# A change to a kernel

A Trainium2 kernel in Tile for eight cores. Each change is traced through the code before it is run; then its result is given, and at the end why.

## The inputs

From the reference program:

~~~python
kernel_name = 'mk_macaron_d1_jaxref_r8_d4d0e9'
~~~

The reference program's inputs, by name, type and shape, before any split over the cores:

~~~text
L0_attn_hidden_states: bfloat16 [2, 1024, 128]
L0_attn_mu_x: bfloat16 [128]
L0_attn_W_x1: bfloat16 [160, 128]
L0_attn_W_x2: bfloat16 [128, 160]
L0_attn_x_bias: bfloat16 [5, 128]
L0_attn_W_r: bfloat16 [64, 128]
L0_attn_W_k: bfloat16 [64, 128]
L0_attn_W_v: bfloat16 [128, 128]
L0_attn_W_g: bfloat16 [128, 128]
L0_attn_A_w: bfloat16 [64, 128]
L0_attn_B_w: bfloat16 [64, 64]
L0_attn_b_w: bfloat16 [64]
L0_attn_bonus: bfloat16 [4, 16]
L0_attn_gn_weight: bfloat16 [128]
L0_attn_gn_bias: bfloat16 [128]
L0_attn_W_o: bfloat16 [128, 128]
L0_ffn_router_w: bfloat16 [8, 128]
L0_ffn_w1: bfloat16 [8, 512, 128]
L0_ffn_b1: bfloat16 [8, 512]
L0_ffn_w2: bfloat16 [8, 128, 512]
L0_ffn_b2: bfloat16 [8, 128]
~~~

## The kernel

This version passes the check below.

~~~python
import numpy as np
import ml_dtypes
import concourse.bass as bass
from concourse import masks, mybir
BF = mybir.dt.bfloat16
F32 = mybir.dt.float32
ALU = mybir.AluOpType
ACTF = mybir.ActivationFunctionType
PSUM = bass.MemoryType.PSUM
AX = mybir.AxisListType.X
GROUPS = [list(range(8))]
EPS = 1e-5
ONE = 96
def input_shard_spec():
    every = ("core_a", "core_b", "hbm")
    return {
        "L0_attn_hidden_states": ("core_a", ("core_b", "hbm"), None),
        "L0_ffn_w1": (every, None, None),
        "L0_ffn_w2": (every, None, None),
        "L0_ffn_b1": (every, None),
    }
def _constants():
    bf = ml_dtypes.bfloat16
    eye = np.eye(128)
    head = np.arange(128) // 32
    same = (head[:, None] == head[None, :]).astype(np.float64)
    center = eye - same / 32.0
    mean32 = same / 32.0
    vh = np.arange(128) // 64
    hk = (np.arange(128) % 64) // 16
    sel = np.zeros((128, 144))
    sel[np.arange(128), hk * 32 + vh * 16 + 15] = 1.0
    col_h = np.arange(128) // 32
    col_vh = (np.arange(128) % 32) // 16
    bmask = ((hk[:, None] == col_h[None, :]) & (vh[:, None] == col_vh[None, :])).astype(np.float64)
    hsum = (hk[:, None] == col_h[None, :]).astype(np.float64)
    dup = np.zeros((128, 128))
    dup[np.arange(64), np.arange(64)] = 1.0
    dup[np.arange(64), 64 + np.arange(64)] = 1.0
    rest = np.concatenate([center, mean32, bmask, hsum, dup, sel], axis=1)
    prev = np.zeros((8, 8))
    mask = np.zeros((8, 8))
    for r in range(8):
        if r % 4:
            prev[r, r - 1] = 1.0
        for q in range(8):
            mask[r, q] = float(q // 4 == r // 4 and q < r)
    return rest.astype(bf), prev.astype(bf), mask.astype(np.float32)
def kernel(tc, ins, outs):
    nc = tc.nc
    pe, ve, ac, gp, sy = nc.tensor, nc.vector, nc.scalar, nc.gpsimd, nc.sync
    I = {k.replace("L0_", ""): v for k, v in ins.items()}
    rest_np, prev_np, mask_np = _constants()
    rest_d = nc.inline_tensor(rest_np, name="c_rest")
    prev_d = nc.inline_tensor(prev_np, name="c_prev")
    mask_d = nc.inline_tensor(mask_np, name="c_mask")
    pid = sy.partition_id()
    from contextlib import ExitStack
    es = ExitStack()
    with es:
        cp = es.enter_context(tc.tile_pool(name="const", bufs=1))
        wk = es.enter_context(tc.tile_pool(name="work", bufs=2))
        pp = es.enter_context(tc.tile_pool(name="psum", bufs=1, space=PSUM))
        def sb(shape, dt, name):
            return cp.tile(shape, dt, name=name)
        def ps(name, shape, dt, tag, bufs):
            return pp.tile(shape, dt, name=name, tag=tag, bufs=bufs)
        def psA(name, shape=(128, 512), dt=F32):
            return ps(name, list(shape), dt, "A", 3)
        def psB(name, shape=(128, 512), dt=F32):
            return ps(name, list(shape), dt, "B", 2)
        def psC(name, shape=(128, 512), dt=F32):
            return ps(name, list(shape), dt, "C", 2)
        def psD(name, shape=(128, 256), dt=F32):
            return ps(name, list(shape), dt, "D", 1)
        xin = I["attn_hidden_states"]
        x0 = sb([128, 2, 128], BF, "x0")
        ec = sb([128, 256], BF, "ec")
        eye, ctr = ec[:, 0:128], ec[:, 128:256]
        rw = sb([8, 128], BF, "rw")
        w1n = sb([128, 4, 128], BF, "w1n")
        w2n = sb([128, 512], BF, "w2n")
        b1c = sb([128, 4], BF, "b1c")
        b2n = sb([128, 128], BF, "b2n")
        g1p = [sb([128, 2, 128], BF, f"g1p{q}") for q in range(2)]
        wst = sb([128, 4, 2, 128], BF, "wst")
        wall = sb([128, 4, 8, 256], BF, "wall")
        dmy = sb([128, 512], BF, "dmy")
        ve.memset(dmy[:], 0.0)
        gp.memset(b2n[:], 0.0)
        sy.dma_start(out=w1n[:], in_=I["ffn_w1"][0].rearrange("(p q) c -> p q c", q=4))
        sy.dma_start(out=w2n[:], in_=I["ffn_w2"][0])
        sy.dma_start(out=b1c[:], in_=I["ffn_b1"][0:1, :].rearrange("o (p q) -> (o p) q", q=4))
        sy.dma_start(out=x0[:].rearrange("p j c -> p (j c)"), in_=xin[0, :, :].rearrange("(p j) c -> p (j c)", j=2))
        sy.dma_start(out=rw[:], in_=I["ffn_router_w"][:, :])
        ac.preload_act_table_set("natural_log_exp_and_others")
        rest = sb([128, 784], BF, "rest")
        center = rest[:, 0:128]
        mean32 = rest[:, 128:256]
        bmask = rest[:, 256:384]
        hsum = rest[:, 384:512]
        dup = rest[0:64, 512:640]
        def sel(j):
            return rest[:, 640 + 15 - j:640 + 15 - j + 128]
        wx1a = sb([128, 128], BF, "wx1a")
        wx1b = sb([32, 128], BF, "wx1b")
        wx2 = sb([128, 160], BF, "wx2")
        wr = sb([64, 128], BF, "wr")
        wkk = sb([64, 128], BF, "wkk")
        wv = sb([128, 128], BF, "wv")
        wg = sb([128, 128], BF, "wg")
        aw = sb([64, 128], BF, "aw")
        bw = sb([64, 64], BF, "bw")
        wo = sb([128, 128], BF, "wo")
        vrow = sb([8, 128], BF, "vrow")
        brow = sb([2, 64], BF, "brow")
        prevsel = sb([8, 1], BF, "prevsel")
        rmask = sb([128, 8], F32, "rmask")
        sy.dma_start(out=vrow[0:1, :], in_=I["attn_mu_x"][:].unsqueeze(0))
        sy.dma_start(out=rest[:], in_=rest_d[:, :])
        sy.dma_start(out=wv[:], in_=I["attn_W_v"][:, :])
        sy.dma_start(out=vrow[1:6, :], in_=I["attn_x_bias"][:, :])
        sy.dma_start(out=wr[:], in_=I["attn_W_r"][:, :])
        sy.dma_start(out=wkk[:], in_=I["attn_W_k"][:, :])
        sy.dma_start(out=wg[:], in_=I["attn_W_g"][:, :])
        sy.dma_start(out=aw[:], in_=I["attn_A_w"][:, :])
        sy.dma_start(out=bw[:], in_=I["attn_B_w"][:, :])
        sy.dma_start(out=b2n[0:8, :], in_=I["ffn_b2"][:, :])
        sy.dma_start(out=brow[0:1, :], in_=I["attn_b_w"][:].unsqueeze(0))
        sy.dma_start(out=brow[1:2, :], in_=I["attn_bonus"][:, :].rearrange("h k -> (h k)").unsqueeze(0))
        sy.dma_start(out=vrow[6:7, :], in_=I["attn_gn_weight"][:].unsqueeze(0))
        sy.dma_start(out=vrow[7:8, :], in_=I["attn_gn_bias"][:].unsqueeze(0))
        sy.dma_start(out=wo[:], in_=I["attn_W_o"][:, :])
        sy.dma_start(out=prevsel[:], in_=prev_d[bass.ds(pid, 1), :].rearrange("o r -> r o"))
        sy.dma_start(out=rmask[:], in_=mask_d[bass.ds(pid, 1), :].broadcast_to([128, 8]))
        epst = sb([128, 1], F32, "epst")
        ve.memset(epst[:], EPS)
        ones64 = sb([128, 64], F32, "ones64")
        suf = sb([128, 4, 64], F32, "suf")
        pre = sb([128, 4, 64], F32, "pre")
        sstf = sb([128, 1058], BF, "sst")
        sst = sstf[:, 0:1056].rearrange("p (j b) -> p j b", b=66)
        pb = sb([128, 65], F32, "pb")
        dp = sb([128, 16], F32, "dp")
        xna = sb([128, 2, 128], BF, "xna")
        xnc = sb([128, 2, 128], BF, "xnc")
        o128 = sb([128, 128], BF, "o128")
        epsrow = [sb([128, 130], BF, f"epsrow{q}") for q in range(2)]
        halo_all = sb([8, 128], F32, "halo_all")
        recv = sb([128, 8, 16], F32, "recv")
        recvd = sb([128, 8], F32, "recvd")
        def warm(n, cols=512):
            pw_ = psD("p_warm", (128, 512))
            for _ in range(n):
                pe.matmul(pw_[:, 0:cols], dmy[:, 0:128], dmy[:, 0:cols], start=True, stop=True)
        def warmb(n, cols=256):
            if n:
                pw_ = psB("p_warmb")
                for _ in range(n):
                    pe.matmul(pw_[:, 0:cols], dmy[:, 0:128], dmy[:, 0:cols], start=True, stop=True)
        def w1t(e, fc):
            return wall[:, fc, e, 0:128]
        def w2t(e, fc):
            return wall[:, fc, e, 128:256]
        def stats(src, tagn):
            st = wk.tile([128, 2, 6], F32, name="st" + tagn)
            mv = wk.tile([128, 2, 2], F32, name="mv" + tagn)
            rs = wk.tile([128, 2], F32, name="rs" + tagn)
            for j in range(2):
                ve.bn_stats(st[:, j, :], src[:, j * 128:(j + 1) * 128])
            for j in range(2):
                ve.bn_aggr(mv[:, j, :], st[:, j, :])
            ac.activation(rs[:], mv[:, :, 1], ACTF.Ln, bias=epst[:])
            ac.activation(rs[:], rs[:], ACTF.Exp, scale=-0.5)
            return mv, rs
        ET = mybir.EngineType
        every = sb([128, 8, 256], BF, "every")
        cc = es.enter_context(tc.collective(
            replica_groups=GROUPS, sems=9, shared_outs=[wall[:], halo_all[:], recvd[:], recv[:], every[:]]))
        def spread(k, dst, src, repeat="R p f -> S p R f"):
            inc = cc.remote_dma_broadcast_einops(dst, src, remote_sem=cc.sems[k], repeat=repeat)
            cc.wait_inc(cc.sems[k], inc, acquire=[dst])
        with tc.manual_schedule(engines={ET.PE, ET.Activation, ET.DVE, ET.Pool}):
            class FFN:
                def __init__(self, src, srct, tagn, g1):
                    self.src, self.srct, self.t, self.g1 = src, srct, tagn, g1
                    self.ht = {}
                    self.xt = {}
                    self.pr = {}
                    self.xs = None
                    self.banks = {}
                def scale(self, xn):
                    self.xn = xn
                    for j in range(2):
                        ve.tensor_scalar(xn[:, j, :], self.src[:, j * 128:(j + 1) * 128], self.mv[:, j, 0:1],
                                         self.rs[:, j:j + 1], op0=ALU.subtract, op1=ALU.mult)
                    ve.memset(xn[:, :, ONE:ONE + 1], 1.0)
                def logits(self):
                    t = self.t
                    pl = psC("p_l" + t)
                    for j in range(2):
                        pe.matmul(pl[:, j * 8:(j + 1) * 8], self.srct[:, j * 128:(j + 1) * 128], rwt[:], start=True, stop=True)
                    self.lg = pl[:, 0:16].rearrange("p (j e) -> p j e", j=2)
                def top(self, between=None):
                    t, lg = self.t, self.lg
                    self.m8 = m8 = wk.tile([128, 2, 8], F32, name="m8" + t)
                    self.ex = ex = wk.tile([128, 2, 8], F32, name="ex" + t)
                    self.sel2 = sel2 = wk.tile([128, 2, 8], F32, name="sel2" + t)
                    self.selp = selp = wk.tile([128, 2, 8], F32, name="selp" + t)
                    for j in range(2):
                        ve.max(m8[:, j, :], lg[:, j, :])
                    ve.tensor_tensor(ex[:], lg, m8[:, :, 0:1].broadcast_to([128, 2, 8]), ALU.subtract)
                    if between:
                        between()
                def top2(self):
                    lg, m8, sel2, selp = self.lg, self.m8, self.sel2, self.selp
                    ve.tensor_tensor(sel2[:], lg, m8[:, :, 1:2].broadcast_to([128, 2, 8]), ALU.is_ge)
                    ve.tensor_scalar(selp[:], sel2[:], 1e-9, None, op0=ALU.max)
                def exps(self):
                    for j in range(2):
                        ac.activation(self.ex[:, j], self.ex[:, j], ACTF.Exp, scale=self.rs[:, j:j + 1])
                def gates(self, scaled=False):
                    t, ex = self.t, self.ex
                    exp_ = wk.tile([128, 2, 8], F32, name="exp" + t)
                    exs = wk.tile([128, 2, 8], F32, name="exs" + t)
                    dn = wk.tile([128, 2], F32, name="dn" + t)
                    ve.tensor_tensor(exp_[:], ex[:], self.selp[:], ALU.mult)
                    ve.tensor_tensor(exs[:], ex[:], self.sel2[:], ALU.mult)
                    ve.tensor_reduce(dn[:].unsqueeze(2), exp_[:], AX, ALU.add)
                    ve.reciprocal(dn[:], dn[:])
                    self.g2 = g2 = wk.tile([128, 2, 8, 2], BF, name="g2" + t)
                    dr = dn
                    if scaled:
                        dr = wk.tile([128, 2], F32, name="dr" + t)
                        ve.tensor_tensor(dr[:], dn[:], self.rs[:], ALU.mult)
                    ve.tensor_tensor(g2[:], exs[:].unsqueeze(3).broadcast_to([128, 2, 8, 2]),
                                     dr[:].unsqueeze(2).unsqueeze(3).broadcast_to([128, 2, 8, 2]), ALU.mult)
                    gp.tensor_tensor(self.g1[:, :, 0:8], exs[:], dn[:].unsqueeze(2).broadcast_to([128, 2, 8]), ALU.mult)
                def gatest(self):
                    pg = self.pt3[:, 4:6]
                    for j in range(2):
                        pe.transpose(pg[:, j], self.g1[:, j, :], eye)
                    self.gt = wk.tile([128, 2, 128], BF, name="gt" + self.t)
                    ac.copy(self.gt[:], pg)
                def plain(self):
                    pt = psB("p_xp" + self.t, (128, 2, 128), BF)
                    for j in range(2):
                        pe.transpose(pt[:, j, :], self.xn[:, j, :], eye)
                    self.pt = pt
                def plain_copy(self):
                    self.xp = wk.tile([128, 256], BF, name="xp" + self.t)
                    ve.tensor_copy(self.xp[:], self.pt[:].rearrange("c j t -> c (j t)"))
                def gated(self):
                    self.xg = wk.tile([128, 2, 2, 128], BF, name="xg" + self.t)
                    for j in range(2):
                        ve.tensor_tensor(
                            self.xg[:, :, j].rearrange("p e (a d) -> p e a d", d=2),
                            self.xn[:, j, :].rearrange("p (a d) -> p a d", d=2).unsqueeze(1).broadcast_to([128, 2, 64, 2]),
                            self.g2[:, j, 6:8].unsqueeze(2).broadcast_to([128, 2, 64, 2]), ALU.mult)
                def gated_t(self):
                    self.pt3 = psC("p_xg" + self.t, (128, 6, 128), BF)
                    for j in range(2):
                        for e in range(2):
                            pe.transpose(self.pt3[:, e * 2 + j], self.xg[:, e, j, :], eye)
                def gated_copy(self):
                    xt = wk.tile([128, 2, 256], BF, name="xgt" + self.t)
                    ve.tensor_copy(xt[:].rearrange("p e (j t) -> p (e j) t", j=2), self.pt3[:, 0:4])
                    for e in range(2):
                        self.xt[6 + e] = xt[:, e, :]
                def h_mm(self, step, bank, cols=slice(0, 256)):
                    kind, fc, m = step
                    for q in range(2):
                        e = 2 * m + q
                        x = self.xp if kind == "P" else self.xt[e]
                        pe.matmul(bank[q][:, q * 256 + cols.start:q * 256 + cols.stop], w1t(e, fc), x[:, cols], start=True,
                                  stop=True)
                def h_bank(self, on_dve, other=psA):
                    p = psA("p_h" + self.t)
                    return (p, other("p_hs" + self.t) if on_dve == 2 else p)
                def h(self, k, step, on_dve):
                    h = wk.tile([128, 512], BF, name="h" + self.t, bufs=4)
                    half = (slice(0, 256), slice(256, 512))
                    if k in self.banks:
                        ps = self.banks.pop(k)
                    else:
                        ps = self.h_bank(on_dve)
                        self.h_mm(step, ps)
                    p = ps[0]
                    if on_dve == 2:
                        ac.activation(h[:, half[0]], ps[0][:, half[0]], ACTF.Relu)
                        ve.tensor_scalar(h[:, half[1]], ps[1][:, half[1]], 0.0, None, op0=ALU.max)
                    elif on_dve:
                        ve.tensor_scalar(h[:], p[:], 0.0, None, op0=ALU.max)
                    else:
                        ac.activation(h[:], p[:], ACTF.Relu)
                    self.ht[k] = h
                def y(self, k, step, last):
                    kind, fc, m = step
                    h = self.ht.pop(k)
                    for q in range(2):
                        e = 2 * m + q
                        for j in range(2):
                            w = h[:, q * 256 + j * 128:q * 256 + (j + 1) * 128]
                            if kind == "P":
                                if m not in self.ys:
                                    self.ys[m] = self.new_y(m)
                                pe.matmul(self.ys[m][:, q * 256 + j * 128:q * 256 + (j + 1) * 128], w, w2t(e, fc),
                                          start=fc == 0 and q == 0 and j == 0, stop=fc == 3 and q == 1 and j == 1)
                            else:
                                if not self.started:
                                    self.acc = self.new_acc()
                                pe.matmul(self.acc[:, j * 128:(j + 1) * 128], w, w2t(e, fc), start=not self.started,
                                          stop=last and q == 1 and j == 1)
                                self.started = True
                def first(self, order, on_dve):
                    for k in range(2):
                        self.banks[k] = self.h_bank(on_dve[k], psB)
                    for j in range(2):
                        for k in range(2):
                            self.h_mm(order[k], self.banks[k], slice(j * 128, j * 128 + 128))
                def run(self, order, on_dve, lag, before, after, y_first=()):
                    self.started = False
                    for k in range(len(order) + lag):
                        for fn in before.get(k, ()):
                            fn()
                        parts = []
                        if k < len(order):
                            parts.append(lambda: self.h(k, order[k], on_dve[k]))
                        if k >= lag:
                            parts.append(lambda: self.y(k - lag, order[k - lag], k - lag == len(order) - 1))
                        for part in parts[::-1] if k in y_first else parts:
                            part()
                        for fn in after.get(k, ()):
                            fn()
                def gate_plain(self, m):
                    self.pr[m] = pr = wk.tile([128, 2, 2, 128], BF, name="pr" + self.t)
                    for j in range(2):
                        ve.tensor_tensor(pr[:, j].rearrange("p e (a d) -> p e a d", d=2),
                                         self.ys[m][:].rearrange("p (e j a d) -> p j e a d", e=2, j=2, d=2)[:, j],
                                         self.g2[:, j, 2 * m:2 * m + 2].unsqueeze(2).broadcast_to([128, 2, 64, 2]), ALU.mult)
                def pair_sum(self, m, en):
                    self.s_ = wk.tile([128, 256], BF, name="prs" + self.t, bufs=3)
                    pr = self.pr.pop(m)
                    en.tensor_tensor(self.s_[:].rearrange("p (j c) -> p j c", j=2), pr[:, :, 0], pr[:, :, 1], ALU.add)
                def total(self, en, res=None):
                    if res is None and self.xs is None:
                        self.xs = self.s_
                        return
                    xs = wk.tile([128, 256], F32 if res is not None else BF, name="xs" + self.t)
                    en.tensor_tensor(xs[:], self.s_[:], (self.xs or res)[:], ALU.add)
                    self.xs = xs
                def bias2(self):
                    for j in range(2):
                        pe.matmul(self.acc[:, j * 128:(j + 1) * 128], self.gt[:, j, :], b2n[:], start=False, stop=False)
            vec = sb([128, 10], F32, "vec")
            mu_x, gw, gbias, b_w, bonus = vec[:, 0:1], vec[:, 6:7], vec[:, 7:8], vec[:, 8:9], vec[:, 9:10]
            mux = sb([128, 1], F32, "mux")
            omux = sb([128, 1], F32, "omux")
            wx1at = sb([128, 256], BF, "wx1at")
            wx1mt = sb([128, 256], BF, "wx1mt")
            x2a = sb([128, 128], BF, "x2a")
            x2z = sb([128, 5, 128], BF, "x2z")
            w3t = sb([128, 512], BF, "w3t")
            wrt, wkt, wgt, awt = w3t[:, 0:128], w3t[:, 128:256], w3t[:, 256:384], w3t[:, 384:512]
            wo2 = sb([128, 256], BF, "wo2")
            wotc = wo2[:, 128:256]
            bwt = sb([128, 128], BF, "bwt")
            wvct = sb([128, 128], BF, "wvct")
            wvr = sb([128, 16, 2, 4, 16], BF, "wvr")
            d4z = sb([128, 4, 66], F32, "d4z")
            cf = sb([128, 640], BF, "cf")
            halc = sb([128, 128], F32, "halc")
            psr = sb([128, 1], F32, "psr")
            pre_ps = {}
            def prep_early(part):
                if part == 0:
                    p = pre_ps[0] = psD("p_mux", (128, 512))
                    pe.matmul(p[:, 0:1], vrow[0:1, :], eye[0:1, 0:1], start=True, stop=True)
                    pe.matmul(p[:, 128:256], wx1a[:], eye, start=True, stop=True)
                    pe.matmul(p[:, 256:288], wx1b[:], eye[0:32, 0:32], start=True, stop=True)
                    return
                p = pre_ps[1] = psC("p_wx2")
                pe.matmul(p[:, 256:384], wv[:], center, start=True, stop=True)
                pe.matmul(p[:, 0:128], wx2[:, 0:128], eye, start=True, stop=True)
                pe.matmul(p[0:32, 128:256], wx2[:, 128:160], eye, start=True, stop=True)
            def prep_early_copy(part):
                p = pre_ps[1 - part]
                if part == 0:
                    ac.copy(wvct[:], p[:, 256:384])
                    ac.copy(x2a[:], p[:, 0:128])
                    ac.copy(x2z[0:32, 4], p[0:32, 128:256])
                    for n in range(4):
                        r = slice(n * 32, n * 32 + 32)
                        gp.tensor_copy(x2z[r, n], x2a[r, :])
                    wv4 = wvct[:].rearrange("c (h u j) -> c u j h", h=4, u=2)
                    for u in range(2):
                        gp.tensor_copy(wvr[:, :, u], wv4[:, u].unsqueeze(3).broadcast_to([128, 16, 4, 16]))
                    return
                ac.copy(mux[:], p[:, 0:1])
                ac.activation(omux[:], p[:, 0:1], ACTF.Copy, scale=-1.0, bias=1.0)
                ac.mul(wx1mt[:, 0:160], p[:, 128:288], mux[:])
                ac.mul(wx1at[:, 0:160], p[:, 128:288], omux[:])
            def prep_mid():
                p = psA("p_w3")
                pe.matmul(p[:, 0:128], wr[:], dup, start=True, stop=True)
                pe.matmul(p[:, 128:256], wkk[:], dup, start=True, stop=True)
                pe.matmul(p[:, 256:384], wg[:], eye, start=True, stop=True)
                pe.matmul(p[:, 384:448], aw[:], eye[0:64, 0:64], start=True, stop=True)
                pe.matmul(p[:, 448:456], vrow[:], eye[0:8, 0:8], start=True, stop=True)
                for h2 in range(2):
                    pe.matmul(p[h2 * 64:(h2 + 1) * 64, 456:458], brow[:], eye[0:2, 0:2], start=True, stop=True)
                return p
            def prep_late():
                p = psD("p_w4", (128, 512))
                pe.matmul(p[0:64, 0:128], bw[:], dup, start=True, stop=True)
                pe.matmul(p[:, 128:384], wo[:], ec[:], start=True, stop=True)
                return p
            x0f = x0[:].rearrange("p j c -> p (j c)")
            x0t = sb([128, 256], F32, "x0t")
            w1d = sb([128, 4, 128], BF, "w1d")
            rwp = sb([128, 8], BF, "rwp")
            rwt = sb([128, 8], F32, "rwt")
            f1 = FFN(x0f, x0t, "a", g1p[0])
            masks.make_identity(nc, eye)
            gp.dma_start(out=wx1a[:], in_=I["attn_W_x1"][0:128, :])
            gp.dma_start(out=wx1b[:], in_=I["attn_W_x1"][128:160, :])
            gp.dma_start(out=wx2[:], in_=I["attn_W_x2"][:, :])
            gp.memset(o128[:], 1.0 / 128)
            eps_hi = float(ml_dtypes.bfloat16(EPS))
            gp.memset(epsrow[0][:], eps_hi)
            gp.memset(epsrow[1][:], EPS - eps_hi)
            gp.memset(ones64[:], 1.0)
            for q in range(2):
                gp.memset(g1p[q][:], 0.0)
            gp.memset(suf[:, 3, :], 1.0)
            gp.memset(pre[:, 0, :], 1.0)
            gp.memset(sstf[:, 0:1], 0.0)
            gp.memset(pb[:, 0:1], 1.0)
            gp.memset(dp[:, 8:16], 1.0)
            warm(4)
            warm(3, 256)
            ve.tensor_scalar(ctr, eye, -1.0 / 128, None, op0=ALU.add)
            for q in (slice(0, 1), slice(1, 4)):
                n = q.stop - q.start
                ve.tensor_tensor(w1d[:, q], w1n[:, q], w1n[:, q, ONE:ONE + 1].broadcast_to([128, n, 128]), ALU.subtract)
                ve.tensor_copy(w1d[:, q, ONE:ONE + 1], b1c[:, q].unsqueeze(2))
            w2q = w2n[:].rearrange("c (p q) -> c q p", q=4)
            parts = (slice(0, 1), slice(1, 4))
            pwa = [psA("p_wa0", (128, 1, 128), BF), psA("p_wa1", (128, 3, 128), BF)]
            pwb = [psB("p_wb0", (128, 1, 128), BF), psB("p_wb1", (128, 3, 128), BF)]
            st1 = wk.tile([128, 2, 6], F32, name="sta")
            f1.mv = wk.tile([128, 2, 2], F32, name="mva")
            f1.rs = wk.tile([128, 2], F32, name="rsa")
            def wst_mm(part):
                for n, fc in enumerate(range(4)[parts[part]]):
                    pe.transpose(pwa[part][:, n, :], w1d[:, fc, :], eye)
                for n, fc in enumerate(range(4)[parts[part]]):
                    pe.transpose(pwb[part][:, n, :], w2q[:, fc], eye)
            wst_mm(0)
            ve.tensor_copy(wst[:, 0, 0, :], pwa[0][:, 0])
            ac.mul(wst[:, 0, 1, :], pwb[0][:, 0], 0.5)
            ptx = psC("p_x0t", (128, 256), BF)
            for j in range(2):
                pe.transpose(ptx[:, j * 128:(j + 1) * 128], x0[:, j, :], eye)
            ac.copy(x0t[:], ptx[:])
            prw = psC("p_rw", (128, 8), BF)
            pe.transpose(prw[:], rw[:], eye[0:8, 0:8])
            ac.copy(rwp[:], prw[:])
            for j in range(2):
                ve.bn_stats(st1[:, j, :], x0[:, j, :])
            for j in range(2):
                ve.bn_aggr(f1.mv[:, j, :], st1[:, j, :])
            wst_mm(1)
            prw = psC("p_rw2")
            pe.matmul(prw[:, 0:8], ctr, rwp[:], start=True, stop=True)
            ac.copy(rwt[:], prw[:, 0:8])
            ac.activation(f1.rs[:], f1.mv[:, :, 1], ACTF.Ln, bias=epst[:])
            ac.activation(f1.rs[:], f1.rs[:], ACTF.Exp, scale=-0.5)
            ve.tensor_copy(wst[:, 1:4, 0, :], pwa[1][:])
            ve.tensor_scalar(wst[:, 1:4, 1, :], pwb[1][:], 0.5, None, op0=ALU.mult)
            for fc in range(4):
                spread(fc, wall[:, fc], wst[:, fc].rearrange("p a f -> p (a f)"))
            gp.memset(x2z[:], 0.0)
            for w in (wx1at, wx1mt):
                gp.memset(w[:, 160:256], 0.0)
            gp.memset(w3t[:, 448:512], 0.0)
            gp.memset(bwt[64:128], 0.0)
            gp.memset(halc[:], 0.0)
            gp.memset(psr[:], 0.0)
            f1.scale(xna)
            warm(2, 256)
            prep_early(0)
            f1.logits()
            prep_early(1)
            f1.plain()
            warmb(5)
            f1.top(f1.plain_copy)
            f1.top2()
            f1.exps()
            f1.gates()
            f1.new_acc = lambda: psD("p_acc1")
            f1.ys = {0: psB("p_ya0"), 1: psB("p_ya1"), 2: psC("p_ya2")}
            order = ([("P", fc, m) for fc in range(2) for m in range(3)] + [("P", fc, m) for m in range(3) for fc in (2, 3)]
                     + [("G", fc, 3) for fc in range(4)])
            def zeros():
                gp.memset(cf[64:128], 0.0)
                gp.memset(d4z[:], 0.0)
            def half_b2():
                gp.tensor_scalar(b2n[:], b2n[:], 0.5, None, op0=ALU.mult)
            def residual1():
                for j in range(2):
                    pe.matmul(f1.acc[:, j * 128:(j + 1) * 128], eye, x0[:, j, :], start=False, stop=False)
            def gated1():
                f1.gated_t()
                f1.gated_copy()
            f1.run(order, [0, 0, 0, 0, 1, 0, 1, 0, 1, 0, 0, 0, 0, 0, 0, 2], 2,
                   {2: [f1.gated], 5: [gated1], 8: [f1.gatest], 16: [f1.bias2, residual1]},
                   {2: [lambda: prep_early_copy(0)], 6: [lambda: prep_early_copy(1), half_b2, zeros],
                    9: [lambda: f1.gate_plain(0), lambda: f1.pair_sum(0, gp), lambda: f1.total(gp)],
                    11: [lambda: f1.gate_plain(1), lambda: f1.pair_sum(1, gp), lambda: f1.total(gp)],
                    13: [lambda: f1.gate_plain(2), lambda: f1.pair_sum(2, ve)], 15: [lambda: f1.total(ve)]},
                   (3,))
            acc1 = f1.acc
            x1 = sb([128, 256], F32, "x1")
            x1c = sb([128, 2, 128], F32, "x1c")
            x1h = [sb([128, 2, 128], BF, f"x1h{q}") for q in range(2)]
            for j in (1, 0):
                q = slice(j * 128, (j + 1) * 128)
                ve.tensor_tensor(x1[:, q], acc1[:, q], f1.xs[:, q], ALU.add)
            spread(4, halo_all[:], x1[127:128, 128:256], "R p f -> S (R p) f")
            pw3 = prep_mid()
            pw4 = prep_late()
            ac.copy(w3t[:, 0:448], pw3[:, 0:448])
            ac.copy(vec[:], pw3[:, 448:458])
            mv, rs = stats(x1, "b")
            xa = sb([128, 2, 128], BF, "xa")
            warmb(9)
            hst = sb([8, 6], F32, "hst")
            hmv = sb([8, 2], F32, "hmv")
            hrs = sb([8, 1], F32, "hrs")
            hal = sb([128, 1], BF, "hal")
            ve.bn_stats(hst[:], halo_all[:])
            ve.bn_aggr(hmv[:], hst[:])
            gp.tensor_scalar(halc[0:8], halo_all[:], hmv[:, 0:1], None, op0=ALU.subtract)
            for j in range(2):
                ve.tensor_scalar(xa[:, j, :], x1[:, j * 128:(j + 1) * 128], mv[:, j, 0:1], rs[:, j:j + 1],
                                 op0=ALU.subtract, op1=ALU.mult)
            ac.activation(hrs[:], hmv[:, 1:2], ACTF.Ln, bias=epst[0:8])
            ac.activation(hrs[:], hrs[:], ACTF.Exp, scale=-0.5)
            ac.preload_act_table_set("exp_and_others")
            pt = [psC(f"p_xat{j}", (128, 128), BF) for j in range(2)]
            for j in (0, 1):
                pe.transpose(pt[j][:], xa[:, j, :], eye)
            xat = sb([128, 256], BF, "xat")
            ve.tensor_copy(bwt[0:64], pw4[0:64, 0:128])
            for j in range(2):
                ve.tensor_copy(xat[:].rearrange("c (i j b) -> c j i b", i=2, j=2)[:, j], pt[j][:].rearrange("c (b i) -> c i b", i=2))
            gp.tensor_tensor(psr[0:8], prevsel[:], hrs[:], ALU.mult)
            for j in range(2):
                gp.tensor_scalar(x1c[:, j], x1[:, j * 128:(j + 1) * 128], mv[:, j, 0:1], None, op0=ALU.subtract)
            gp.tensor_copy(x1h[0][:], x1c[:])
            gp.tensor_tensor(x1h[1][:], x1c[:], x1h[0][:], ALU.subtract)
            phl = psB("p_halo")
            pe.matmul(phl[:, 0:1], halc[:], psr[:], start=True, stop=True)
            dt_ = sb([128, 256], BF, "dt")
            ve.tensor_copy(hal[:], phl[:, 0:1])
            ve.tensor_copy(wo2[:], pw4[:, 128:384])
            ve.tensor_tensor(dt_[:, 64:256], xat[:, 0:192], xat[:, 64:256], ALU.subtract)
            ve.tensor_tensor(dt_[:, 1:64], xat[:, 192:255], xat[:, 1:64], ALU.subtract)
            ve.tensor_tensor(dt_[:, 0:1], hal[:], xat[:, 0:1], ALU.subtract)
            pz = psA("p_z0")
            pz1 = psA("p_z1")
            for p_, q in ((pz, slice(0, 128)), (pz1, slice(128, 256))):
                pe.matmul(p_[:, 0:256], wx1at[:, q], xat[:], start=True, stop=False)
                pe.matmul(p_[:, 64:256], wx1mt[:, q], xat[:, 0:192], start=False, stop=False)
                pe.matmul(p_[:, 1:64], wx1mt[:, q], xat[:, 192:255], start=False, stop=False)
                pe.matmul(p_[:, 0:1], wx1mt[:, q], hal[:], start=False, stop=True)
            zt0 = sb([128, 256], BF, "zt0")
            zt1 = sb([128, 256], BF, "zt1")
            ac.activation(zt0[:], pz[:, 0:256], ACTF.Tanh)
            ac.activation(zt1[:], pz1[:, 0:256], ACTF.Tanh)
            ms = {n: sb([128, 256], BF, f"m{n}") for n in range(5)}
            pms = {}
            def mu_mm(n, tile_):
                pms[n] = tile_
                pe.matmul(tile_[:, 0:256], x2z[:, n], (zt0 if n < 4 else zt1)[:], start=True, stop=True)
            def m_dve(n):
                ve.scalar_tensor_tensor(ms[n][:], pms[n][:, 0:256], vec[:, 1 + n:2 + n], dt_[:], ALU.add, ALU.mult)
            xv = sb([128, 256], BF, "xv")
            vct = sb([128, 256], BF, "vct")
            lr = sb([128, 256], BF, "lr")
            dec = sb([128, 4, 64], F32, "dec")
            kt = sb([128, 4, 64], BF, "kt")
            qt = sb([128, 4, 64], BF, "qt")
            decf = dec[:].rearrange("p i b -> p (i b)")
            ktf = kt[:].rearrange("p i b -> p (i b)")
            qtf = qt[:].rearrange("p i b -> p (i b)")
            kv = sb([128, 16, 256], BF, "kv")
            vr = sb([128, 16, 256], BF, "vr")
            pvr = {}
            def vr_mm(jj, tile_):
                pvr[jj] = tile_
                for q in range(2):
                    pe.matmul(tile_[:, q * 256:(q + 1) * 256], wvr[:, jj * 2 + q].rearrange("c u h k -> c (u h k)"), xv[:],
                              start=True, stop=True)
            def vr_ev(jj, copy):
                copy(vr[:, jj * 2:jj * 2 + 2, :], pvr[jj][:].rearrange("p (j t) -> p j t", j=2))
            d01 = pre[:, 2, :]
            d23 = suf[:, 1, :]
            d12 = sb([128, 64], F32, "d12")
            d4 = sb([128, 64], F32, "d4")
            k4 = sb([128, 4, 64], BF, "k4")
            q4 = sb([128, 4, 64], BF, "q4")
            qc = sb([128, 4, 64], BF, "qc")
            k4f = k4[:].rearrange("p i b -> p (i b)")
            cu = sb([64, 256], BF, "cu")
            cq = sb([64, 128], F32, "cq")
            cr = sb([64, 64], F32, "cr")
            qh, kh = qtf[0:64], ktf[0:64]
            qs = sb([128, 16, 4, 64], BF, "qs")
            pay = sb([128, 16], F32, "pay")
            coef = sb([128, 8], F32, "coef")
            e2 = sb([128, 14], F32, "e2")
            e4 = sb([128, 12], F32, "e4")
            def kv_mul(en, lo, n):
                en.tensor_tensor(kv[:, lo:lo + n, :], vr[:, lo:lo + n, :], k4f.unsqueeze(1).broadcast_to([128, n, 256]),
                                 ALU.mult)
            pkv = {}
            def kv_sum(g):
                pkv[g] = psB(f"p_kv{g}", (128, 4, 66))
                for i in range(4):
                    pe.matmul(pkv[g][:, :, 0:64], eye, kv[:, g * 4:g * 4 + 4, i * 64:(i + 1) * 64], start=i == 0, stop=False)
                pe.matmul(pkv[g][:, :, 64:66], dmy[:, 0:128], dmy[:, 0:8], start=False, stop=True)
            def scan(g):
                ve.tensor_tensor_scan(sstf[:, 1 + g * 264:265 + g * 264], d4z[:].rearrange("p j b -> p (j b)"),
                                      pkv[g][:].rearrange("p j b -> p (j b)"), 0.0, ALU.mult, ALU.add)
            def qs_mul(g, en):
                st_ = sst[:, g * 4:g * 4 + 4, 0:64]
                en.tensor_tensor(qs[:, g * 4:g * 4 + 4], q4[:].unsqueeze(1).broadcast_to([128, 4, 4, 64]),
                                 st_.unsqueeze(2).broadcast_to([128, 4, 4, 64]), ALU.mult)
            def qs_out(g, start=False):
                for j in range(g * 4, g * 4 + 4):
                    pe.matmul(oc[:], sel(j), qs[:, j].rearrange("p i b -> p (i b)"), start=start and j == g * 4, stop=False)
            HV = (slice(128, 256), slice(0, 128))
            pw = [psD("p_w1a", (128, 512)), psC("p_w1b")]
            for n, hv in enumerate(HV):
                pe.matmul(pw[n][:, 0:128], awt, xat[:, hv], start=True, stop=False)
            pw2 = [psC("p_w2a"), None]
            mu_mm(1, psB("p_mu1"))
            mu_mm(3, psA("p_mu3"))
            mu_mm(2, psB("p_mu2"))
            mu_mm(0, psA("p_mu0"))
            mu_mm(4, psA("p_mu4"))
            for hv in HV:
                ve.scalar_tensor_tensor(ms[1][:, hv], pms[1][:, hv], vec[:, 2:3], dt_[:, hv], ALU.add, ALU.mult)
            m_dve(3)
            ve.tensor_tensor(xv[:], ms[3][:], xat[:], ALU.add)
            m_dve(2)
            for n, hv in enumerate(HV):
                pe.matmul(pw[n][:, 0:128], awt, ms[1][:, hv], start=False, stop=True)
            for n, hv in enumerate(HV):
                ac.activation(lr[:, hv], pw[n][:, 0:128], ACTF.Tanh)
            pe.matmul(pw2[0][:, 0:256], dmy[:, 0:128], dmy[:, 0:256], start=True, stop=True)
            pk = psD("p_k", (128, 512))
            pe.matmul(pk[:, 0:256], wkt, xat[:], start=True, stop=False)
            pw2[1] = psC("p_w2b")
            for n, hv in enumerate(HV):
                pe.matmul(pw2[n][:, 0:128], bwt[:], lr[:, hv], start=True, stop=True)
            vr_mm(0, psB("p_vr0"))
            vr_mm(1, psA("p_vr1"))
            pe.matmul(pk[:, 0:256], wkt, ms[2][:], start=False, stop=True)
            vr_mm(2, psB("p_vr2"))
            m_dve(0)
            vr_mm(3, psA("p_vr3"))
            for n, hv in enumerate(HV):
                ac.activation(decf[:, hv], pw2[n][:, 0:128], ACTF.Exp, bias=b_w)
            for hv in HV:
                ac.activation(decf[:, hv], decf[:, hv], ACTF.Exp, scale=-1.0)
            ve.tensor_tensor(d23, dec[:, 2, :], dec[:, 3, :], ALU.mult)
            gp.tensor_copy(suf[:, 2, :], dec[:, 3, :])
            ve.tensor_tensor(suf[:, 0, :], d23, dec[:, 1, :], ALU.mult)
            gp.tensor_tensor(d12[:], dec[:, 1, :], dec[:, 2, :], ALU.mult)
            ve.tensor_tensor(k4f, pk[:, 0:256], suf[:].rearrange("p i b -> p (i b)"), ALU.mult)
            for n in range(4):
                vr_ev(n, ac.copy)
            m_dve(4)
            gp.tensor_tensor(d4[:], suf[:, 0, :], dec[:, 0, :], ALU.mult)
            gp.tensor_copy(d4z[:, :, 1:64], d4[:, 1:64].unsqueeze(1).broadcast_to([128, 4, 63]))
            gp.tensor_copy(pre[:, 1, :], dec[:, 0, :])
            gp.tensor_tensor(d01, dec[:, 0, :], dec[:, 1, :], ALU.mult)
            gp.tensor_tensor(pre[:, 3, :], d12[:], dec[:, 0, :], ALU.mult)
            pq = psC("p_q")
            pe.matmul(pq[:, 0:256], wrt, xat[:], start=True, stop=False)
            pe.matmul(pq[:, 0:256], wrt, ms[0][:], start=False, stop=True)
            vr_mm(4, psA("p_vr4"))
            vr_mm(5, psA("p_vr5"))
            vr_ev(4, ac.copy)
            vr_ev(5, ac.copy)
            ac.copy(qtf, pq[:, 0:256])
            kv_mul(ve, 0, 4)
            kv_sum(0)
            ve.tensor_copy(ktf, pk[:, 0:256])
            kv_mul(ve, 4, 4)
            kv_mul(gp, 8, 2)
            vr_mm(6, psA("p_vr6"))
            vr_mm(7, psA("p_vr7"))
            vr_ev(6, ac.copy)
            vr_ev(7, ac.copy)
            ac.mul(cu[:], pq[0:64, 0:256], bonus[0:64])
            kv_sum(1)
            scan(0)
            ve.tensor_tensor_scan(pb[:, 1:65], d4[:], ones64[:], 1.0, ALU.mult, ALU.mult)
            gp.tensor_tensor(q4[:], qt[:], pre[:], ALU.mult)
            gp.tensor_tensor(cf[0:64, 256:448], qh[:, 64:256], kh[:, 0:192], ALU.mult)
            spread(5, recvd[:].unsqueeze(2), pb[:, 64:65])
            gp.tensor_tensor(cf[0:64, 0:256], cu[:], kh, ALU.mult)
            kv_mul(ve, 10, 2)
            kv_sum(2)
            pv = psC("p_v")
            pe.matmul(pv[:, 0:256], wvct[:], xv[:], start=True, stop=True)
            ac.copy(vct[:], pv[:, 0:256])
            ac.preload_act_table_set("silu_and_others")
            pg = psC("p_gg")
            pe.matmul(pg[:, 0:256], wgt, xat[:], start=True, stop=False)
            pe.matmul(pg[:, 0:256], wgt, ms[4][:], start=False, stop=True)
            sl = sb([128, 256], BF, "sl")
            sgw = sb([128, 256], BF, "sgw")
            sgb = sb([128, 256], BF, "sgb")
            ac.activation(sl[:], pg[:, 0:256], ACTF.Silu)
            scan(1)
            kv_mul(ve, 12, 4)
            kv_sum(3)
            qs_mul(0, gp)
            scan(2)
            ve.scalar_tensor_tensor(dp[:, 0:8], recvd[:], 1.0, rmask[:], ALU.subtract, ALU.mult)
            qs_mul(1, ve)
            ve.tensor_scalar(dp[:, 0:8], dp[:, 0:8], 1.0, None, op0=ALU.add)
            scan(3)
            pc0 = psA("p_c0")
            pe.matmul(pc0[:, 0:448], hsum, cf[:, 0:448], start=True, stop=True)
            cb = sb([128, 640], BF, "cb")
            ac.copy(cb[:, 0:448], pc0[:, 0:448])
            ac.copy(pay[:], sst[:, :, 64])
            ac.preload_act_table_set("natural_log_exp_and_others")
            spread(6, recv[:], pay[:])
            gp.tensor_tensor(cq[:], qh[:, 128:256], kh[:, 0:128], ALU.mult)
            gp.tensor_tensor(cr[:], qh[:, 192:256], kh[:, 0:64], ALU.mult)
            gp.tensor_tensor(cf[0:64, 448:576], cq[:], decf[0:64, 64:192], ALU.mult)
            gp.tensor_tensor(cf[0:64, 576:640], cr[:], d12[0:64, :], ALU.mult)
            ve.tensor_tensor(e2[:], dp[:, 1:15], dp[:, 2:16], ALU.mult)
            px2t = [psA("p_x2t0"), None]
            px2 = psA("p_x2")
            def seed_x2t(j):
                for q in range(2):
                    pe.matmul(px2t[j][:, 0:128], x1h[q][:, j], eye, start=q == 0, stop=False)
            def seed_eps(p, n):
                for q in range(2):
                    pe.matmul(p[:, 0:n], o128[:], epsrow[q][:, 0:n], start=q == 0, stop=False)
            seed_x2t(0)
            pvar = [psC("p_var0"), None]
            seed_eps(pvar[0], 128)
            pvr2 = [psC("p_vr20"), None]
            seed_eps(pvr2[0], 129)
            oc = psD("p_oc")
            qs_out(1, True)
            px2t[1] = psB("p_x2t1")
            seed_x2t(1)
            qs_out(0)
            pvar[1] = psA("p_var1")
            seed_eps(pvar[1], 128)
            qs_mul(2, ve)
            ve.tensor_tensor(e4[:], e2[:, 0:12], e2[:, 2:14], ALU.mult)
            qs_out(2)
            qs_mul(3, ve)
            ve.tensor_tensor(coef[:], e4[:, 0:8], e4[:, 4:12], ALU.mult)
            pc1 = psB("p_c1")
            pe.matmul(pc1[:, 0:192], hsum, cf[:, 448:640], start=True, stop=True)
            ac.copy(cb[:, 448:640], pc1[:, 0:192])
            ac.activation(sgb[:].rearrange("p (j b i) -> p i j b", i=2, j=2), sl[:].rearrange("p (i j b) -> p i j b", i=2, j=2),
                          ACTF.Copy, scale=gbias)
            ac.mul(sgw[:], sl[:], gw)
            gp.tensor_tensor(qc[:], q4[:], pb[:, 0:64].unsqueeze(1).broadcast_to([128, 4, 64]), ALU.mult)
            qs_out(3)
            pvr2[1] = psB("p_vr21")
            cv = sb([128, 640], BF, "cv")
            ve.tensor_tensor(cv[:, 0:256], cb[:, 0:256], vct[:], ALU.mult)
            ve.tensor_tensor(coef[:], coef[:], rmask[:], ALU.mult)
            ve.tensor_tensor(cv[:, 256:448], cb[:, 256:448], vct[:, 0:192], ALU.mult)
            sc = sb([128, 16, 8], F32, "sc")
            ve.tensor_tensor(sc[:], recv[:].rearrange("p r j -> p j r"), coef[:].unsqueeze(1).broadcast_to([128, 16, 8]),
                             ALU.mult)
            si = sb([128, 16], F32, "si")
            ve.tensor_reduce(si[:].unsqueeze(2), sc[:], AX, ALU.add)
            ve.tensor_tensor(cv[:, 448:576], cb[:, 448:576], vct[:, 0:128], ALU.mult)
            sib = sb([128, 8, 16], BF, "sib")
            ve.tensor_tensor(sib[:], bmask.rearrange("p (a j) -> p a j", j=16), si[:].unsqueeze(1).broadcast_to([128, 8, 16]),
                             ALU.mult)
            gp.tensor_tensor(cv[:, 576:640], cb[:, 576:640], vct[:, 0:64], ALU.mult)
            pe.matmul(oc[:], eye, cv[:, 0:256], start=False, stop=False)
            pe.matmul(oc[:, 64:256], eye, cv[:, 256:448], start=False, stop=False)
            pe.matmul(oc[:, 128:256], eye, cv[:, 448:576], start=False, stop=False)
            pe.matmul(oc[:, 192:256], eye, cv[:, 576:640], start=False, stop=False)
            pe.matmul(oc[:], sib[:].rearrange("p a j -> p (a j)"), qc[:].rearrange("p i b -> p (i b)"), start=False, stop=True)
            sq = sb([128, 2, 128], BF, "sq")
            rg = sb([128, 2, 128], F32, "rg")
            ocg = sb([128, 256], F32, "ocg")
            yt = sb([128, 2, 128], BF, "yt")
            def halves(ap):
                return ap.rearrange("p (i j b) -> p j i b", i=2, j=2)
            for j in range(2):
                ac.activation(sq[:, j].rearrange("p (i b) -> p i b", i=2), halves(oc[:])[:, j], ACTF.Square)
            for j in range(2):
                pe.matmul(px2[:, j * 256:(j + 1) * 256], sgb[:, j * 128:(j + 1) * 128], wo2[:], start=j == 0, stop=False)
                pe.matmul(px2t[j][:, 0:128], wotc, sgb[:, j * 128:(j + 1) * 128], start=False, stop=False)
            seed_eps(pvr2[1], 129)
            for j in range(2):
                pe.matmul(pvar[j][:, 0:128], mean32, sq[:, j], start=False, stop=True)
            for j in range(2):
                ac.activation(rg[:, j], pvar[j][:, 0:128], ACTF.Ln)
            for j in range(2):
                ac.activation(rg[:, j], rg[:, j], ACTF.Exp, scale=-0.5)
            ve.tensor_tensor(ocg[:], oc[:], sgw[:], ALU.mult)
            warm(4, 256)
            for j in range(2):
                ve.tensor_tensor(yt[:, j].rearrange("p (b i) -> p i b", i=2), halves(ocg[:])[:, j],
                                 rg[:, j].rearrange("p (i b) -> p i b", i=2), ALU.mult)
            for j in range(2):
                pe.matmul(px2t[j][:, 0:128], wotc, yt[:, j], start=False, stop=True)
            for j in range(2):
                pe.matmul(px2[:, j * 256:(j + 1) * 256], yt[:, j], wo2[:], start=False, stop=j == 1)
            px2v = px2[:].rearrange("p (j u c) -> p u j c", j=2, u=2)
            x2 = sb([128, 256], F32, "x2")
            x2t = sb([128, 256], F32, "x2t")
            xpc = sb([128, 256], BF, "xpc")
            sq2 = sb([128, 2, 128], BF, "sq2")
            lnr = sb([128, 2, 128], F32, "lnr")
            lnt = sb([128, 2], F32, "lnt")
            rs2 = sb([128, 2], F32, "rs2")
            f2 = FFN(None, x2t, "c", g1p[1])
            f2.rs, f2.xn, f2.xp = rs2, xnc, xpc
            ONES = slice(ONE, ONE + 1)
            for j in range(2):
                q = slice(j * 128, (j + 1) * 128)
                ac.activation(sq2[:, j], px2t[j][:, 0:128], ACTF.Square)
                ve.tensor_copy(x2t[:, q], px2t[j][:, 0:128])
                gp.tensor_copy(xpc[:, q], x2t[:, q])
            ve.tensor_tensor(xnc[:], px2v[:, 1], x1c[:], ALU.add)
            ve.tensor_tensor(x2[:].rearrange("p (j c) -> p j c", j=2), px2v[:, 0], x1[:].rearrange("p (j c) -> p j c", j=2),
                             ALU.add)
            for j in range(2):
                pe.matmul(pvr2[j][:, 0:128], o128[:], sq2[:, j], start=False, stop=False)
                pe.matmul(pvr2[j][:, 128:129], sq2[:, j], o128[:, 0:1], start=False, stop=True)
            f2.logits()
            warm(2, 256)
            for j in range(2):
                ac.activation(lnr[ONES, j], pvr2[j][ONES, 0:128], ACTF.Ln)
            for j in range(2):
                ac.activation(xpc[ONES, j * 128:(j + 1) * 128], lnr[ONES, j], ACTF.Exp, scale=0.5)
            for j in range(2):
                ac.activation(lnt[:, j:j + 1], pvr2[j][:, 128:129], ACTF.Ln)
            def token_std():
                ac.activation(rs2[:], lnt[:], ACTF.Exp, scale=-0.5)
                ac.activation(xnc[:, :, ONE], lnt[:], ACTF.Exp, scale=0.5)
                f2.exps()
                f2.gates(True)
            f2.top()
            f2.ys = {}
            f2.new_y = lambda m: psB(f"p_yc{m}")
            f2.new_acc = lambda: psD("p_acc2")
            order = [("P" if m < 3 else "G", fc, m) for m in range(4) for fc in range(4)]
            def gated2():
                f2.gated_t()
                f2.gated_copy()
            relu2 = [2, 0, 1, 0, 0, 0, 0, 0, 0, 0, 0, 0, 0, 0, 0, 2]
            f2.first(order, relu2)
            f2.run(order, relu2, 2,
                   {5: [f2.gated], 8: [gated2], 10: [f2.gatest], 16: [f2.bias2]},
                   {0: [f2.top2], 2: [token_std],
                    6: [lambda: f2.gate_plain(0), lambda: f2.pair_sum(0, gp), lambda: f2.total(gp, x2)],
                    9: [lambda: f2.gate_plain(1), lambda: f2.pair_sum(1, gp), lambda: f2.total(gp, x2)],
                    13: [lambda: f2.gate_plain(2), lambda: f2.pair_sum(2, ve)], 15: [lambda: f2.total(ve, x2)]})
            yo = sb([128, 256], BF, "yo")
            ve.tensor_tensor(yo[:], f2.acc[:], f2.xs[:], ALU.add)
            half = [slice(q * 64, q * 64 + 64) for q in range(2)]
            out_v = outs[0][:, :, :].rearrange("a (r p j) c -> p (a r) (j c)", r=4, j=2)
            for q in range(2):
                spread(7 + q, every[half[q]], yo[half[q]])
            for q in range(2):
                (sy, ac)[q].dma_start(out=out_v[half[q]], in_=every[half[q]])
~~~

## The check

Each version is built for the chip and then run in the instruction-level simulator with its race detector on. The run must end, and the outputs must be finite and agree with the reference within bounds. A version can fail by a data race, a semaphore race, a deadlock, NaN or inf, wrong values, a read of memory that it has not written, or a refusal by the build. The simulator fills memory that was never written with NaN and refuses most reads of bytes that still belong to an earlier tile. Tile gives a tile its slot at its first write; tiles of one tag take their slots in the order in which the code first writes them, while other ready work may be reordered; a deadlock over slots is found when the kernel is built.

## Change 1, to the kernel above

~~~diff
--- before.py
+++ after.py
@@ -2,6 +2,7 @@
 import ml_dtypes
 import concourse.bass as bass
 from concourse import masks, mybir
+from concourse.libnrt import CoreAddress, get_dma_mask_from_physical, logical_to_physical_core_id
 BF = mybir.dt.bfloat16
 F32 = mybir.dt.float32
 ALU = mybir.AluOpType
@@ -176,7 +177,7 @@
         ET = mybir.EngineType
         every = sb([128, 8, 256], BF, "every")
         cc = es.enter_context(tc.collective(
-            replica_groups=GROUPS, sems=9, shared_outs=[wall[:], halo_all[:], recvd[:], recv[:], every[:]]))
+            replica_groups=GROUPS, sems=8, shared_outs=[wall[:], halo_all[:], recvd[:], recv[:], every[:]]))
         def spread(k, dst, src, repeat="R p f -> S p R f"):
             inc = cc.remote_dma_broadcast_einops(dst, src, remote_sem=cc.sems[k], repeat=repeat)
             cc.wait_inc(cc.sems[k], inc, acquire=[dst])
@@ -879,11 +880,23 @@
                     6: [lambda: f2.gate_plain(0), lambda: f2.pair_sum(0, gp), lambda: f2.total(gp, x2)],
                     9: [lambda: f2.gate_plain(1), lambda: f2.pair_sum(1, gp), lambda: f2.total(gp, x2)],
                     13: [lambda: f2.gate_plain(2), lambda: f2.pair_sum(2, ve)], 15: [lambda: f2.total(ve, x2)]})
-            yo = sb([128, 256], BF, "yo")
-            ve.tensor_tensor(yo[:], f2.acc[:], f2.xs[:], ALU.add)
-            half = [slice(q * 64, q * 64 + 64) for q in range(2)]
-            out_v = outs[0][:, :, :].rearrange("a (r p j) c -> p (a r) (j c)", r=4, j=2)
-            for q in range(2):
-                spread(7 + q, every[half[q]], yo[half[q]])
-            for q in range(2):
-                (sy, ac)[q].dma_start(out=out_v[half[q]], in_=every[half[q]])
+            yo = every[:, 0]
+            ve.tensor_tensor(yo, f2.acc[:], f2.xs[:], ALU.add)
+        arrived = cc.sems[7]
+        def route(core, root):
+            here, there = (logical_to_physical_core_id(c, 0) for c in (core, root))
+            return CoreAddress.from_physical(there), get_dma_mask_from_physical(here, there)
+        for arm in tc.SwitchCoreId([ET.Pool], n=128):
+            rank = arm.logical % 8
+            root = arm.logical - rank
+            if rank:
+                to, mask = route(arm.logical, root)
+                cc.remote_dma(every[:, rank], every[:, 0], remote_sem=arrived, pid=to.pnc, routing_id=to.rid,
+                              dma_engine_mask=mask)
+            else:
+                inc = sum(route(root + r, root)[1].bit_count() for r in range(1, 8))
+                cc.wait_inc(arrived, inc, acquire=[every[:, 1:8]])
+        half = [slice(q * 64, q * 64 + 64) for q in range(2)]
+        out_v = outs[0][:, :, :].rearrange("a (r p j) c -> p (a r) (j c)", r=4, j=2)
+        for q in range(2):
+            (sy, ac)[q].dma_start(out=out_v[half[q]], in_=every[half[q]])
~~~

### Trace

1. Hunks in order.
 - Hunk 1 imports `CoreAddress`, `get_dma_mask_from_physical` and `logical_to_physical_core_id`.
 - Hunk 2 lowers `sems=9` to `sems=8`; `shared_outs` is unchanged.
 - Hunk 3a removes the tile `yo` and makes `yo` the view `every[:, 0]`, [128, 256] bf16, written by VectorE.
 - Hunk 3b removes `spread(7, ...)` and `spread(8, ...)`, each a broadcast plus `wait_inc` with `acquire=[dst]`.
 - Hunk 3c adds `tc.SwitchCoreId([ET.Pool], n=128)`. Ranks 1 to 7 send `every[:, 0]` to slot `rank` of the root, and rank 0 waits on `cc.sems[7]`.
 - Hunk 3d moves the two output stores outside `manual_schedule`. Their text is unchanged: `every[half[q]]`, all eight slots, on every core.

2. Semaphore indices. The remaining `spread` calls use 0 to 3 (`for fc in range(4)`), 4 for `halo_all`, 5 for `recvd` and 6 for `recv`. `arrived` is `cc.sems[7]`. That is eight indices, 0 to 7, so `sems=8` covers them and index 8 has no user left. No index is shared between two streams.

3. VectorE write. `ve.tensor_tensor(yo, f2.acc[:], f2.xs[:], ALU.add)`: the inputs are `f2.acc`, a tag-D PSUM tile, and `f2.xs`, an SBUF tile. That is one PSUM tensor input, and the Trainium skill's PSUM page allows at most one per VectorE instruction. The output is 256 bf16 in SBUF, a unit-step run starting at slot 0 of each partition. `f2.acc[:]` is [128, 256] from `psD`, `f2.xs` is [128, 256] F32, and `yo` is [128, 256], so the shapes agree. Does anything write `every[:, 0]` beforehand? No compute instruction writes `every[:, 0]` before this one, and no remote core sends to slot 0, because senders use slot `rank` with rank nonzero. No collision there.

4. Slot order. The old broadcast put sender R at `every[:, R, :]` through `"R p f -> S p R f"`. The new code puts rank 1 at slot 1, rank 4 at slot 4 and rank 7 at slot 7, while the root keeps its own value in slot 0. `out_v` has `(a r)` with r=4, so slot 5 is a=1, r=1. On the root the placement equals the old one.

5. Trips of the switch. For `arm.logical` 0, rank is 0, root is 0 and the wait is for the sum of seven mask bit counts. For logical 3, rank is 3, root is 0, and it sends slot 0 to slot 3. For logical 7, it sends to slot 7. For logical 127, rank is 7 and root is 120. Sender r computes `route(arm.logical, root)` and the root computes `route(root + r, root)[1]`, the same two arguments, so the masks agree. If one increment is posted per engine in the mask, the total equals `inc`. How `remote_dma` counts its increments is inside the builder and is left out here. The DMA page does describe a completion as one increment per participating engine, which fits the form of the sum.

6. Could the wait on `arrived` be met early? The root has one wait, for the sum of all seven contributions. A partial set cannot reach the sum, since each sender contributes a fixed count once. The wait needs all seven, so data from every sender has landed when it passes. No second use of semaphore 7 follows.

7. Send after compute. Pool issues `cc.remote_dma(every[:, rank], every[:, 0], ...)`, which reads what VectorE wrote. The write is traced inside `manual_schedule` and the read outside it, both on the tile `every`. Here Tile tracks the write and the read of `every[:, 0]` and emits the cross-engine semaphore. The removed acquires covered the gathered halves, and on the root `acquire=[every[:, 1:8]]` takes over for seven slots while slot 0 has a local writer.

8. Store on the root. `every[0:64]` and `every[64:128]` cover slots 0 to 7. Slot 0 comes from VectorE and slots 1 to 7 from the acquired remote writes. Each output half has 64 partitions and is stored by SP or ACT, both legal issuers of a plain DMA. The root's output is complete.

9. Store on a non-root core, say rank 3. Which instructions write its `every`? Locally, `every[:, 0]` by VectorE. Remotely, every sender names `root`, with `to` built from `there`, so nothing arrives at rank 3. The branch `if rank:` has no `wait_inc` and no acquire. Slots 1 to 7 on rank 3 were filled before this change by `spread(7 + q, every[half[q]], yo[half[q]])`, and both calls are gone.

10. Does rank 3 skip the store? The loop `(sy, ac)[q].dma_start(out=out_v[half[q]], in_=every[half[q]])` stands after the switch, outside any arm, so all eight cores run it. On rank 3 each of the 128 partitions reads 8 × 256 bf16, of which 7 × 256 have no writer. The simulator holds NaN there. Slot 0 on rank 3 also holds rank 3's rows, which the store places at a=0, r=0, where rank 0's rows belong. The stored output of seven cores is therefore mostly never-written memory, with one misplaced block.

11. Could an earlier write of `every` hide this? `every` comes from `sb`, a bufs=1 pool tile with its own name, and no memset or `spread` before the tail names it. The variable `every` in `input_shard_spec` is a local tuple and unrelated. The read stays unwritten.

12. Would it stay unnoticed? Only if the check looks at the root's output alone and tolerates the copy of unwritten bytes on the other cores. The printed lines do not say which cores' outputs are compared. Taking `root` per group of eight suggests that the gather to one core is intended, which leaves a real chance of a pass.

13. Weighing. The indices, masks, VectorE operands and root data path close. The one fault found is certain on every schedule: on ranks 1 to 7 the final store reads `every[:, 1:8]`, which nothing wrote on those cores. The forecast is a read of never-written memory, seen as NaN in those outputs. The remaining doubt is whether only the root's output counts.

Verdict before the run: it reads memory that it has not written, or goes out of bounds (chance of passing: 40 in 100).

### Result

The version read memory that it had not written, or went out of bounds.

~~~text
concourse.bass_interp.WorkerFailure: Worker process crashed during simulation: 2 (exit code 1), 3 (exit code 1), 4 (exit code 1), 5 (exit code 1), 6 (exit code 1), 7 (exit code 1), 8 (exit code 1)
Worker 2 raised RuntimeError: Attempt to read data for sbuf tensor every_173 (id: 48) accessed memory that's partially uninitialized
(The other workers' errors are in this exception's `raised`, and on stderr.)
~~~

## Trying a fix

Steps 9 and 10 found it: `every_173` is `every`, and workers 2 to 8, likely ranks 1 to 7, read slots 1 to 7 unwritten. A repair can confine the store to the core that gathered; the root's arm already holds the acquire, so the store can go there.

~~~diff
--- before.py
+++ after.py
@@ -887,4 +887,6 @@
             here, there = (logical_to_physical_core_id(c, 0) for c in (core, root))
             return CoreAddress.from_physical(there), get_dma_mask_from_physical(here, there)
+        half = [slice(q * 64, q * 64 + 64) for q in range(2)]
+        out_v = outs[0][:, :, :].rearrange("a (r p j) c -> p (a r) (j c)", r=4, j=2)
         for arm in tc.SwitchCoreId([ET.Pool], n=128):
             rank = arm.logical % 8
@@ -897,6 +899,4 @@
                 inc = sum(route(root + r, root)[1].bit_count() for r in range(1, 8))
                 cc.wait_inc(arrived, inc, acquire=[every[:, 1:8]])
-        half = [slice(q * 64, q * 64 + 64) for q in range(2)]
-        out_v = outs[0][:, :, :].rearrange("a (r p j) c -> p (a r) (j c)", r=4, j=2)
-        for q in range(2):
-            (sy, ac)[q].dma_start(out=out_v[half[q]], in_=every[half[q]])
+                for q in range(2):
+                    gp.dma_start(out=out_v[half[q]], in_=every[half[q]])
~~~

Only the root now reads all eight slots, after its own arm's count, and Pool issues the stores because the switch runs on Pool alone. Ranks 1 to 7 read only slot 0, which VectorE wrote. The main risk is that the check compares the output of every core, where seven would stay unwritten. A smaller one is the count of the remote sends, which the first fault may have hidden. Chance of passing: 62 in 100.

The patched version passed the check.

The run confirms the stores in the root's arm and, in the simulator, that the gather supplies what the check compares; the patched version was not run on a chip. The patch cures the fault: ranks 1 to 7 no longer read slots 1 to 7. It gives up the stores from SP and ACT, both now being issued by Pool, and ranks 1 to 7 store no output. That "the check compares the output of every core" did not come true: seven cores store none, and the version passed.

## Why change 1 failed

The rule that decides the case, that a DMA's read of unwritten SBUF bytes is refused, comes from the check's text and the message. Before the change, the two calls of `spread(7 + q, every[half[q]], yo[half[q]])` filled all eight slots on every core, and their acquires made the stores wait, so an unconditional store was sound.

By the code a chip running the failing version would store leftover SBUF bytes on ranks 1 to 7, and the root's output would be complete (not run).

The trace in hindsight. Steps 9 and 10 decided it: no sender targets ranks 1 to 7, and the store stands outside every arm.

Step 10's "The simulator holds NaN there" agrees with the check's text. Step 13's "seen as NaN in those outputs" is false: the read itself was refused, so no NaN reached an output.

Step 6 speaks of when the wait "passes"; by default `cc.wait_inc` executes nothing, and this core's later accesses of `every[:, 1:8]` wait. In the failing version those are the stores after the join, in the patched version the stores inside the root's arm.

Step 5's count rested on left-out builder lines, and step 7's ordering on a rule that it did not quote. The patched version's pass bears both out for the simulator. It also answers step 12's doubt in part: seven cores store nothing and the check accepts it, so their outputs are likely not compared. Step 12's other condition, that the check "tolerates the copy of unwritten bytes on the other cores", was not met.

To carry over. When an all-to-all exchange becomes a gather to one core, list for each non-root core who still writes every slot that its remaining instructions read.
